# A change to a kernel

A Trainium2 kernel in raw Bass. Each change is traced through the code before it is run; then its result is given, and at the end why.

## The inputs

From the reference program:

~~~python
kernel_name = 'mk_cond_seq_d4_seqx_r4_3467d0'
~~~

The reference program's inputs, by name, type and shape:

~~~text
x: float32 [16, 256, 256]
cond_256: float32 [16, 64]
L0_cond_attn_gamma_w: float32 [256, 64]
L0_cond_attn_beta_w: float32 [256, 64]
L0_cond_W_q: float32 [256, 256]
L0_cond_W_k: float32 [256, 256]
L0_cond_W_v: float32 [256, 256]
L0_cond_W_o: float32 [256, 256]
L0_cond_attn_alpha_w: float32 [256, 64]
L0_cond_ffn_gamma_w: float32 [256, 64]
L0_cond_ffn_beta_w: float32 [256, 64]
L0_cond_gate_w: float32 [1024, 256]
L0_cond_hidden_w: float32 [1024, 256]
L0_cond_out_w: float32 [256, 1024]
L0_cond_out_b: float32 [256]
L0_cond_ffn_alpha_w: float32 [256, 64]
L1_cond_norm_w: float32 [256, 64]
L1_cond_up_w: float32 [2048, 256]
L1_cond_down_w: float32 [256, 1024]
L2_cond_Wd: float32 [128, 256]
L2_cond_bd: float32 [128]
L2_cond_Wu: float32 [256, 128]
L2_cond_bu: float32 [256]
L2_cond_Wdd: float32 [32768, 64]
L2_cond_bdd: float32 [32768]
L2_cond_Wdu: float32 [32768, 64]
L2_cond_bdu: float32 [32768]
L3_cond_weight: float32 [256]
L3_cond_bias: float32 [256]
L3_cond_lin_w: float32 [256, 64]
L3_cond_lin_b: float32 [256]
~~~

## The kernel

This version passes the check below. Parts that the changes do not touch are left out, as marked.

~~~python
from contextlib import ExitStack
import concourse.bass as bass
from concourse import mybir
F32 = mybir.dt.float32
F32R = mybir.dt.float32r
BF16 = mybir.dt.bfloat16
ALU = mybir.AluOpType
ACT = mybir.ActivationFunctionType
AX_X = mybir.AxisListType.X
P = 128
NB, T, D = 16, 256, 256
C = 64
DC = D // P
TT = T // P
H, DH = 16, 16
NPAIR = H // 2
# ... lines 17 to 29 left out
class Batch:
    def __init__(self, i, off=0):
        self.i, self.off = i, off
    def of(self, mul, add=0):
        return self.i * mul + (self.off * mul + add)
    def follows(self):
        return not isinstance(self.i, int) or self.i + self.off > 0
class Count:
    def __init__(self, sem, per=1):
        self.sem, self.per = sem, per
    def at(self, batch, k=None, back=0):
        return batch.of(self.per, (self.per if k is None else k) - back * self.per)
# ... lines 42 to 45 left out
def build(nc, xT, condT, w_cond, w_qkvT, w_oT, w_ghT, w_outT, out_b, w_upT, w_downT,
          w_hyper, head_rows, adapt_w, adapt_b, bd, bu, ln_w, ln_b, lin_b, ident_in, out):
    with ExitStack() as ctx:
        def sb(name, shape, dt=F32, stack=ctx):
            return stack.enter_context(nc.sbuf_tensor(name, shape, dt))
        def sem(name, per=1):
            return Count(ctx.enter_context(nc.semaphore(name)), per)
# ... lines 53 to 55 left out
        q_dram = nc.dram_tensor("q_dram", [H * DH, 2, T], F32, kind="Internal").ap()
        k_dram = nc.dram_tensor("k_dram", [H * DH, 2, T], F32, kind="Internal").ap()
# ... lines 58 to 72 left out
        with ExitStack() as early:
            w_raw = sb("w_raw", [P, 5, 2048], stack=early)
# ... lines 75 to 99 left out
        k_stack = sb("k_stack", [P, H, T], F32R)
        q_stack = sb("q_stack", [P, NPAIR, T], F32R)
        few_rows = sb("few_rows", [P, T])
        max_rows = few_rows[0:H, :].bitcast(F32R)
        zero_row = few_rows[32:32 + NPAIR, :]
        one_row = few_rows[64:64 + NPAIR, :]
        v_aug = sb("v_aug", [P, TT, H, 2 * DH])
# ... lines 107 to 114 left out
        first_rows, second_rows = few_rows[0:H // 2, :].bitcast(F32R), den_raw[0:H // 2, :].bitcast(F32R)
# ... lines 116 to 128 left out
            adapt_bias = sb("adapt_bias", [P, 512], stack=st)
# ... lines 130 to 150 left out
        raw = [(w_ghT[0:P, :], gh_hi[:, 0, :], gh_lo[:, 0, :]),
# ... lines 152 to 156 left out
        NRAW = len(raw)
        silu_g = sb("silu_g", [P, 2, T])
        act_f = sb("act_f", [P, 2, T])
# ... lines 160 to 185 left out
        qk_dram_w, stack_dma = sem("qk_dram_w", 32), sem("stack_dma", 16 * 14)
        h1_split, qkv_hi, qkv_lo = sem("h1_split", 2), sem("qkv_hi"), sem("qkv_lo")
        first_k_dma, x_ahead = sem("first_k_dma"), sem("x_ahead")
        max_dma = sem("max_dma", 32)
        par_f_dma, adapt_dma, out_dma = sem("par_f_dma", 16), sem("adapt_dma", 64), sem("out_dma", 16)
        n1_act, n1_pe, n1_dve = sem("n1_act", 3), sem("n1_pe"), sem("n1_dve", 6)
        n2_act, n2_pe, n2_dve, n2_hi = sem("n2_act", DC + 2), sem("n2_pe"), sem("n2_dve", 7), sem("n2_hi")
        n3_act, n3_pe, n3_dve, n3_hi, n3_lo = sem("n3_act", 3), sem("n3_pe"), sem("n3_dve", 4), sem("n3_hi", DC), sem("n3_lo", DC)
        n4_act, n4_pe, n4_dve = sem("n4_act", 2), sem("n4_pe", 2), sem("n4_dve", 5)
        q_mm, k_mm, v_mm = sem("q_mm"), sem("k_mm"), sem("v_mm", TT)
        qk_hi, qk_lo, v_ready = sem("qk_hi", 2), sem("qk_lo", 2), sem("v_ready", 2)
        max_mm, max_red = sem("max_mm", 16), sem("max_red", 16)
        max_t, max_row = sem("max_t"), sem("max_row")
        half_t, half_row, half_dma = sem("half_t"), sem("half_row"), sem("half_dma")
        s_mm, s_exp, pv_mm = sem("s_mm", 16), sem("s_exp", 16), sem("pv_mm", 4)
        den_act, o_dve, o_act = sem("den_act", 4), sem("o_dve", 16), sem("o_act", 2)
        n1_sum, n3_sum, n4_sum = sem("n1_sum"), sem("n3_sum"), sem("n4_sum", 2)
        wo_mm, x1_dve, x1_bias = sem("wo_mm", DC), sem("x1_dve", 2), sem("x1_bias", DC)
        g_mm, g_silu, g_dve, g_hi, g_lo = (sem(n, FC) for n in ("g_mm", "g_silu", "g_dve", "g_hi", "g_lo"))
        fo_mm, x2_dve = sem("fo_mm", FC), sem("x2_dve", DC)
        u_mm, u_gelu, u_dve = sem("u_mm", 8), sem("u_gelu", 8), sem("u_dve", 8)
        q_dve, qT_mm, qT_dve = sem("q_dve", 14), sem("qT_mm", 2), sem("qT_dve", 2)
        d_mm, y_dve, yT_mm, x3_dve, x2_cp = sem("d_mm", TT), sem("y_dve", 2), sem("yT_mm"), sem("x3_dve"), sem("x2_cp")
        adapt_w_ready, ad_mm, ad_h, au_mm, x4_dve = (sem("adapt_w_ready"), sem("ad_mm"), sem("ad_h"), sem("au_mm"),
                                                     sem("x4_dve", 2))
        y4_ln, x5_pool = sem("y4_ln"), sem("x5_pool", 4)
        t_qT, t_down, t_y, t_yT, t_x3, t_ad, t_adh, t_au, t_mean, t_xc, t_sq, t_var, t_ln, t_guess, t_mul = (
            sem(n) for n in ("t_qT", "t_down", "t_y", "t_yT", "t_x3", "t_ad", "t_adh", "t_au", "t_mean", "t_xc", "t_sq", "t_var",
                             "t_ln", "t_guess", "t_mul"))
        t_x4, t_newton, t_out = sem("t_x4", DC), sem("t_newton", 3), sem("t_out")
        t_part, t_out_dve = sem("t_part", TT * UC), sem("t_out_dve")
        TURN, DOWN = (0, 2), (1, 4)
        cond_in, cond_late, vec_in, small_in, qkv_in, wo_in = sem("cond_in"), sem("cond_late"), sem("vec_in"), sem("small_in"), sem("qkv_in"), sem("wo_in")
        raw_in = [sem(f"raw_in{i}") for i in range(NRAW)]
        down_in, cond_mm, cond_out, init_dma = sem("down_in"), sem("cond_mm"), sem("cond_out"), sem("init_dma")
# ... lines 221 to 227 stand in the diff
        hyper_out = [sem(f"hyper_out{i}") for i in range(4)]
        TABLE = 9 + 3 * DC
        EARLY = 6
        HYPER_DVE = (2, 12, 13)
        BESIDE = (1, 2, 4, 5, 7, 8)
        TERNARY = 4 + 3 * 4
        def rows(t):
            return t.rearrange("(c p) t -> p c t", p=P)
        def bat(b):
            return b.of(1)
        def batch_of(tensor, b):
            return tensor[bass.ds(bat(b), 1)].rearrange("o a b -> (o a) b")
        def cond_of(b, first, last):
            return cond_dram[:, bass.ds(bat(b), 1), first * DC:(last + 1) * DC].rearrange("p o k -> p (o k)")
        def hyper_load(eng, n):
            if n >= 3:
                eng.wait_ge(hyper_mm.sem, n - 2 if n < EARLY + 2 else n - 1)
            eng.dma_start(hyper[slot(n)][:], w_hyper[:, n * HYW:(n + 1) * HYW]).then_inc(landed(n)[0], 16)
        def hyper_store(eng, n):
            eng.dma_start(delta_dram[4 * n:4 * n + 4].rearrange("g r n -> (g r) n"), hyper_s[n % 4])\
                .then_inc(hyper_out[n % 4].sem, 16)
        def stack_k(eng, count):
            for a in range(2):
                even = slice(64 * a, 64 * a + 32, 2)
                odd = slice(64 * a + 1, 64 * a + 32, 2)
                third = slice(64 * a + 32, 64 * a + 64, 2)
                for rows_at, part in ((even, 0), (odd, 0), (third, 1)):
                    src = k_dram[:, part].rearrange("(m a r) n -> a r m n", a=2, r=DH)[a]
                    to = k_stack[rows_at].rearrange("r (m a) n -> r a m n", a=2)[:, a]
                    eng.dma_start(to.bitcast(F32), src).then_inc(count.sem, 16)
# ... lines 258 to 269 left out
        def starts(b):
            return b is not None and not b.follows()
        with nc.Block() as block:
            @block.sync
            def _(sp):
# ... lines 275 to 280 left out
                def write_qk(b):
                    for x, dram in enumerate((q_dram, k_dram)):
# ... lines 283 to 289 left out
                        sp.dma_start(dram.rearrange("(t p) l n -> p t (l n)", p=P),
                                     qk_split[:, x].rearrange("p t l n -> p t (l n)").bitcast(F32)).then_inc(qk_dram_w.sem, 16)
                def stack_qk(b):
# ... lines 293 to 296 left out
                    sp.wait_ge(qk_dram_w.sem, qk_dram_w.at(b))
# ... lines 298 to 315 left out
                def rows_half(src, half, done):
                    at = slice(half * (NPAIR // 2), (half + 1) * (NPAIR // 2))
                    for par in range(2):
                        sp.dma_start(q_stack[64 * par + 63:64 * par + 64, at, :].bitcast(F32), src[par:H // 2:2, :].bitcast(F32))\
                            .then_inc(done.sem, 16)
                def run(a, f, g, nxt):
# ... lines 322 to 351 left out
                    if starts(a):
                        sp.wait_ge(half_row.sem, 1)
                        sp.wait_ge(max_mm.sem, 8)
                        rows_half(first_rows, 0, half_dma)
                    if a:
# ... lines 357 to 360 left out
                        if not starts(a):
                            for par in range(2):
                                sp.dma_start(q_stack[64 * par + 63:64 * par + 64, :, :].bitcast(F32),
                                             max_rows[par:H:2, :].bitcast(F32)).then_inc(max_dma.sem, 16)
                    if starts(a):
                        rows_half(second_rows, 1, max_dma)
# ... lines 367 to 384 left out
                    if starts(a):
                        sp.dma_start(w_raw[:, 3, :], raw[3][0]).then_inc(raw_in[3].sem, 16)
# ... lines 387 to 447 left out
                sp.wait_ge(out_dma.sem, 16 * (NB + 1))
            @block.gpsimd
            def _(pool):
                def layer_out(b):
                    pool.wait_ge(adapt_dma.sem, adapt_dma.at(b))
                    pool.wait_ge(n4_dve.sem, n4_dve.at(b))
                    pool.tensor_tensor(xc[:], xc[:], y4[:].rearrange("p (o t) -> p o t", o=1).broadcast_to([P, DC, T]), ALU.mult)\
                        .then_inc(x5_pool.sem, 1)
                    pool.wait_ge(x5_pool.sem, x5_pool.at(b, 1))
                    pool.tensor_tensor(pool_idle, pool_idle, pool_idle, ALU.mult).then_inc(x5_pool.sem, 1)
                    for c in range(DC):
                        pool.tensor_scalar(xc[:, c, :], xc[:, c, :], neg_w2[:, c:c + 1], par_g[:, c:c + 1], ALU.mult, ALU.add)\
                            .then_inc(x5_pool.sem, 1)
                def sum_a(b):
                    pool.wait_ge(n1_act.sem, n1_act.at(b, 1))
                    pool.tensor_tensor(h1[:, 0, :], h1[:, 0, :], h1[:, 1, :], ALU.add).then_inc(n1_sum.sem, 1)
                def split_a(b):
                    pool.wait_ge(n1_dve.sem, n1_dve.at(b))
                    pool.tensor_tensor(pool_idle, pool_idle, pool_idle, ALU.mult)
                    pool.tensor_copy(h1_hi[:], h1[:]).then_inc(h1_split.sem, 1)
                    pool.wait_ge(h1_split.sem, h1_split.at(b, 1, back=2))
                    pool.tensor_tensor(h1_lo[:], h1[:], h1_hi[:].bitcast(F32), ALU.subtract).then_inc(h1_split.sem, 1)
                def sum_g(b):
                    pool.wait_ge(n3_act.sem, n3_act.at(b, 1))
                    pool.tensor_tensor(sq3[:, 0, :], sq3[:, 0, :], sq3[:, 1, :], ALU.add).then_inc(n3_sum.sem, 1)
                def sum_x(b):
                    pool.wait_ge(x4_dve.sem, x4_dve.at(b))
                    pool.tensor_tensor(adapt_h[:], x3[:, 0, :], x3[:, 1, :], ALU.add).then_inc(n4_sum.sem, 1)
                def sum_square_x(b):
                    pool.wait_ge(n4_act.sem, n4_act.at(b, 1))
# ... lines 478 to 487 stand in the diff
                            .then_inc(w_lo.sem, 1)
                def run(a, f, g, nxt):
                    if f:
                        for c in range(FC):
                            pool.wait_ge(g_hi.sem, g_hi.at(f, c + 1))
                            if f.follows() or c > 2:
                                pool.wait_ge(fo_mm.sem, fo_mm.at(f, c - 2))
                            pool.tensor_tensor(act_lo[:, c % 3, :], act_f[:, c % 2, :], act_hi[:, c % 3, :].bitcast(F32),
# ... lines 496 to 503 stand in the diff
                        if starts(g):
                            pool.wait_ge(table.sem, TABLE)
                            pool.wait_ge(consts.sem, 6)
                            pool.wait_ge(init_pool.sem, 1)
                        pool.wait_ge(adapt_dma.sem, adapt_dma.at(g))
                        pool.tensor_tensor(adapt[:], adapt[:], adapt_base[:], ALU.add).then_inc(adapt_w_ready.sem, 1)
                    if f and nxt:
                        split_a(nxt)
                    if g:
                        sum_x(g)
                    if f:
                        sum_g(f)
                    if g:
                        sum_square_x(g)
                        layer_out(g)
                def adapter_weights(b):
                    pool.wait_ge(adapt_dma.sem, adapt_dma.at(b))
                    pool.tensor_tensor(adapt[:], adapt[:], adapt_base[:], ALU.add).then_inc(adapt_w_ready.sem, 1)
                def drain(f, g):
                    for c in range(FC):
                        pool.wait_ge(g_hi.sem, g_hi.at(f, c + 1))
                        pool.wait_ge(fo_mm.sem, fo_mm.at(f, c - 2))
                        pool.tensor_tensor(act_lo[:, c % 3, :], act_f[:, c % 2, :], act_hi[:, c % 3, :].bitcast(F32),
                                           ALU.subtract).then_inc(g_lo.sem, 1)
                        if c == 0:
                            adapter_weights(g)
                    layer_out(g)
                    adapter_weights(f)
                pool.memset(pool_idle, 0.0).then_inc(init_pool.sem, 1)
                pool.memset(k_stack[:].bitcast(F32), 0.0).then_inc(init_pool.sem, 1)
                pool.wait_ge(init_dma.sem, 32)
                pool.wait_ge(qk_dram_w.sem, qk_dram_w.at(Batch(0)))
# ... lines 536 to 546 stand in the diff
                hyper_load(pool, 4)
                hyper_load(pool, 5)
                low_part(2)
                pool.wait_ge(stack_dma.sem, stack_dma.at(Batch(1), 16 * 8))
                for n in range(EARLY, EARLY + 2):
                    hyper_load(pool, n)
                whole(pool, run, drain)
            @block.tensor
            def _(pe):
                def mean(at, src):
                    for c in range(DC):
                        mm = pe.matmul(at, mean_w[:], src[:, c, :], start=(c == 0), stop=(c == DC - 1))
                    return mm
                def mean_of_sum(at, total):
                    return pe.matmul(at, mean_w[:], total, start=True, stop=True)
                def norm_a(b, summed=False):
                    pe.wait_ge(n1_act.sem, n1_act.at(b, 1))
                    if summed:
                        pe.wait_ge(n1_sum.sem, n1_sum.at(b, back=2))
                        mean_of_sum(bank[4][:, 0:T], h1[:, 0, :]).then_inc(n1_pe.sem, 1)
                    else:
                        mean(bank[4][:, 0:T], h1).then_inc(n1_pe.sem, 1)
                def in_parts(b):
                    return not isinstance(b.i, int) or b.i + b.off >= 2
                def qkv_terms(b):
                    if in_parts(b):
                        pe.wait_ge(h1_split.sem, h1_split.at(b, back=2))
                        pe.wait_ge(qkv_lo.sem, 1)
                        return [(w, h, c) for w, h in ((w_qkv_hi, h1_hi), (w_qkv_lo, h1_hi), (w_qkv_hi, h1_lo)) for c in range(DC)]
                    pe.wait_ge(n1_dve.sem, n1_dve.at(b))
                    return [(w_qkv, h1, c) for c in range(DC)]
# ... lines 578 to 616 left out
                def max_turn(b):
                    pe.wait_ge(max_red.sem, max_red.at(b))
                    for t in range(TT):
                        mm = pe.transpose(bank[0][0:H, t * P:(t + 1) * P], neg_max[:, t].rearrange("p m a -> p (m a)"), ident[:])
                    mm.then_inc(max_t.sem, 1)
                def half_turn(half, done):
# ... lines 623 to 625 left out
                    for t in range(TT):
                        mm = pe.transpose(bank[4][0:H // 2, half * T + t * P:half * T + (t + 1) * P],
# ... lines 628 to 630 left out
                def scores(b, h, nxt=None):
                    if h == 0 and starts(b):
                        pe.wait_ge(half_dma.sem, 32)
                    if h == 6 and starts(b):
                        pe.wait_ge(max_row.sem, max_row.at(b))
                    if h == (8 if starts(b) else 0):
                        pe.wait_ge(max_dma.sem, max_dma.at(b))
# ... lines 638 to 684 left out
                def ffn_out(b, c):
                    pe.wait_ge(g_lo.sem, g_lo.at(b, c + 1))
                    if c == 0:
                        pe.wait_ge(x1_dve.sem, x1_dve.at(b))
                        if starts(b):
                            pe.wait_ge(w_lo.sem, 12)
# ... lines 691 to 718 left out
                def up(b, n, last=False):
                    t, c = n // UC, n % UC
                    if n == 0:
                        if starts(b):
                            pe.wait_ge(w_lo.sem, 20)
# ... lines 724 to 756 left out
                        for t in range(TT):
                            mm = pe.transpose(halves(6)[:, m, t * P:(t + 1) * P], mlp_y[:, t, m * P:(m + 1) * P], ident[:])
                    mm.then_inc(yT_mm.sem, 1)
                def adapter_down(b):
                    pe.wait_ge(adapt_w_ready.sem, adapt_w_ready.at(b))
                    pe.wait_ge(x3_dve.sem, x3_dve.at(b))
                    for c in range(DC):
                        mm = pe.matmul(bank[7][:, 0:T], adapt[:, c * BN:(c + 1) * BN], x3[:, c, :], start=(c == 0), stop=(c == DC - 1))
                    mm.then_inc(ad_mm.sem, 1)
                def adapter_up(b):
                    pe.wait_ge(ad_h.sem, ad_h.at(b))
                    for m in range(DC):
                        mm = pe.matmul(halves(6)[:, m, :], adapt[:, 256 + m * P:256 + (m + 1) * P], adapt_h[:], start=True, stop=True)
                    mm.then_inc(au_mm.sem, 1)
                def ln_mean(b):
                    pe.wait_ge(n4_sum.sem, n4_sum.at(b, 1))
                    mean_of_sum(bank[7][:, 0:T], adapt_h[:]).then_inc(n4_pe.sem, 1)
                def ln_var(b):
                    pe.wait_ge(n4_sum.sem, n4_sum.at(b, 2))
                    mean_of_sum(bank[6][:, 0:T], sq4[:, 0, :]).then_inc(n4_pe.sem, 1)
                def hyper_product(n):
                    landed_sem, landed_value = landed(n)
                    pe.wait_ge(landed_sem, landed_value)
                    if n >= 2:
                        if n - 2 in HYPER_DVE:
                            pe.wait_ge(hyper_ev_dve.sem, by_dve(n - 2))
                        else:
                            pe.wait_ge(hyper_ev.sem, by_act(n - 2))
                    for j in range(4):
                        mm = pe.matmul(bank[6 + n % 2][32 * j:32 * j + 32, :], cond_t[:],
                                       hyper[slot(n)][:, j * 512:(j + 1) * 512], start=True, stop=True,
# ... lines 788 to 799 stand in the diff
                        if f and c < FC:
                            gate(f, c)
                        if g and c == 1:
                            q_turn(g, 0)
                        if g and c == 6:
                            q_turn(g, 1)
                        if a and c < FC - 1:
                            for n in maxima(c):
                                max_scores(a, n)
                        if a and c == FC - 1:
                            if starts(a):
                                half_turn(1, max_t)
                            else:
                                max_turn(a)
                        if starts(a) and c == 4:
                            pe.wait_ge(small_in.sem, 16 * 6)
                            half_turn(0, half_t)
                        if nxt and f and c == FC:
                            pe.wait_ge(g_dve.sem, g_dve.at(f, 7))
                            norm_a(nxt, summed=True)
                        if g and c == FC + 1:
                            mlp_down(g, 0)
                        if f and c >= 2:
                            ffn_out(f, c - 2)
                        if a and c == FC - 2:
                            max_scores(a, 15)
                        if starts(f) and c in BESIDE:
                            hyper_product(EARLY + BESIDE.index(c))
                    if a:
                        for h in range(0, 3):
                            scores(a, h)
# ... lines 831 to 835 left out
                    for t in range(4):
                        if a:
# ... lines 838 to 842 left out
                            if starts(a) and t == 2:
                                pe.wait_ge(ternary.sem, 2)
# ... lines 845 to 995 left out
                pe.wait_ge(ternary.sem, 1)
# ... lines 997 to 1000 left out
            def _(act):
# ... lines 1002 to 1019 left out
                def split_qk(b, second=False):
                    if second:
                        act.wait_ge(qk_dram_w.sem, qk_dram_w.at(b, back=1))
# ... lines 1023 to 1033 left out
                def max_row_out(b):
                    act.wait_ge(max_t.sem, max_t.at(b))
                    if b.follows():
                        act.wait_ge(max_dma.sem, max_dma.at(b, back=1))
                    act.activation(max_rows, bank[0][0:H, 0:T], ACT.Copy).then_inc(max_row.sem, 1)
                def half_row_out(half, src_done, to, done):
                    act.wait_ge(src_done.sem, 1)
                    act.activation(to, bank[4][0:H // 2, half * T:(half + 1) * T], ACT.Copy).then_inc(done.sem, 1)
                def exps(b, h):
                    act.wait_ge(s_mm.sem, s_mm.at(b, h + 1))
                    if h == 0:
                        act.wait_ge(qk_dram_w.sem, qk_dram_w.at(b if b.follows() else Batch(1)))
                    if h >= SLOTS:
                        act.wait_ge(pv_mm.sem, pv_mm.at(b, (h - SLOTS) // 4 + 1))
                    act.activation(probs[:, h % SLOTS], halves(SCORE_BANKS[h]), ACT.Exp, scale=float(H / D) ** 0.5).then_inc(s_exp.sem, 1)
# ... lines 1049 to 1056 left out
                def den_guess(b, u):
                    act.wait_ge(o_dve.sem, o_dve.at(b, 8 * u + 3))
                    act.activation(den_y[:], den[:], ACT.Ln).then_inc(den_act.sem, 1)
                    act.wait_ge(den_act.sem, den_act.at(b, 2 * u + 1))
                    act.activation(den_y[:], den_y[:], ACT.Exp, scale=-1.0).then_inc(den_act.sem, 1)
# ... lines 1062 to 1127 left out
                    act.wait_ge(n4_pe.sem, n4_pe.at(b))
                    if b.follows():
                        act.wait_ge(x5_pool.sem, x5_pool.at(b, 1, back=1))
                    act.activation(y4[:], bank[6][:, 0:T], ACT.Ln, bias=eps_ln).then_inc(y4_ln.sem, 1)
                    act.wait_ge(y4_ln.sem, y4_ln.at(b))
                    act.activation(y4[:], y4[:], ACT.Exp, scale=-0.5).then_inc(n4_act.sem, 1)
                def hyper_out_piece(n):
                    act.wait_ge(hyper_mm.sem, n + 1)
                    if n >= 4:
                        act.wait_ge(hyper_out[n % 4].sem, 16 * (n // 4))
                    act.activation(hyper_s[n % 4], bank[6 + n % 2][:], ACT.Copy, scale=0.1).then_inc(hyper_ev.sem, 1)
                    act.wait_ge(hyper_ev.sem, by_act(n))
                    hyper_store(act, n)
                def raw_load(n):
                    src, dst = raw[n][0], w_raw[:, n, :]
                    if len(src.shape) == 3:
                        dst = dst.rearrange("p (c n) -> p c n", n=D)
                    act.dma_start(dst, src).then_inc(raw_in[n].sem, 16)
                def high_part(n):
                    act.wait_ge(raw_in[n].sem, 16)
                    if n >= 3:
                        act.wait_ge(cond_mm.sem, 2)
                        act.wait_ge(ternary.sem, TERNARY)
                    act.activation(raw[n][1], w_raw[:, n, :], ACT.Copy).then_inc(w_hi.sem, 1)
                def run(a, f, g, nxt):
                    if f:
                        act.preload_act_table_set("silu_and_others")
                    for c in range(FC + 1):
                        if a and c == FC and not starts(a):
                            max_row_out(a)
# ... lines 1158 to 1163 stand in the diff
                        if f and c < FC:
                            silu(f, c)
                        if nxt and f and c == 1:
# ... lines 1167 to 1177 stand in the diff
                    if f:
                        act.preload_act_table_set("natural_log_exp_and_others")
                    if nxt and f:
                        guess_a(nxt)
                    if starts(f):
                        hyper_out_piece(11)
# ... lines 1184 to 1192 stand in the diff
                                hyper_out_piece(h // 8)
                    if a:
                        masked(a)
                    if f:
                        square_g(f)
                        for c in range(DC):
                            hi_g(f, c)
                    if a:
                        den_guess(a, 1)
                    if nxt and f:
                        split_qk(nxt)
                    if starts(f):
                        hyper_out_piece(14)
                        hyper_out_piece(15)
                    if starts(a):
                        hyper_out_piece(3)
                    if g:
                        square_x(g)
                    if a:
                        square_f(a)
                    if f:
                        guess_g(f)
                    if g:
                        guess_x(g)
                    if a:
                        guess_f(a)
                    if starts(a):
                        high_part(2)
                    if starts(f):
                        for s in range(4):
# ... lines 1223 to 1254 left out
                        if c == 2:
                            bias_x1(f)
                        if c >= 1:
                            act_high(f, c - 1)
                    act.preload_act_table_set("natural_log_exp_and_others")
                    square_x(g)
                    square_g(f)
                    for c in range(DC):
                        hi_g(f, c)
                    guess_x(g)
                    guess_g(f, 3)
                    act.preload_act_table_set("gelu_and_others")
                    for n in range(8):
                        gelu(f, n)
                    act.preload_act_table_set("natural_log_exp_and_others")
                    act.wait_ge(x5_pool.sem, x5_pool.at(g))
                    act.wait_ge(adapt_dma.sem, adapt_dma.at(f))
                    act.wait_ge(consts.sem, 6)
                    tail_square(0)
                    tail_square(1)
                    tail_guess(0)
                    tail_guess(1)
                    tail_out(0)
                    tail_out(1)
                act.preload_act_table_set("natural_log_exp_and_others")
                act.wait_ge(x_in_dma.sem, 32)
                square(h1[:], x_in[:], n1_act)
                act.wait_ge(consts.sem, 4)
                guess_a(Batch(0))
                split_qk(Batch(0))
                act.wait_ge(init_dve.sem, 4)
# ... lines 1286 to 1293 stand in the diff
                    act.activation(tanh_t[:, c, :], bank[5][:, (14 + c) * NB:(15 + c) * NB], ACT.Tanh,
                                   bias=lin_b_c[:, c:c + 1]).then_inc(tanh_act.sem, 1)
                act.preload_act_table_set("natural_log_exp_and_others")
# ... lines 1297 to 1302 stand in the diff
            def _(dve):
                def newton(b, y, n, eps, count, k, to=None):
                    v = bank[n][:, 0:T]
                    dve.scalar_tensor_tensor(v, v, eps, y[:], ALU.add, ALU.mult).then_inc(count.sem, 1)
                    dve.wait_ge(count.sem, count.at(b, k + 1))
                    dve.tensor_tensor(v, v, y[:], ALU.mult).then_inc(count.sem, 1)
                    dve.wait_ge(count.sem, count.at(b, k + 2))
                    to = y[:] if to is None else to
                    dve.scalar_tensor_tensor(to, v, 3.0, y[:], ALU.subtract, ALU.mult).then_inc(count.sem, 1)
                    dve.wait_ge(count.sem, count.at(b, k + 3))
                def wide(y):
                    return y.rearrange("p (o t) -> p o t", o=1).broadcast_to([P, DC, T])
                def norm_a(b, x=x_in):
                    dve.wait_ge(n1_act.sem, n1_act.at(b))
                    newton(b, y1, 4, EPS_RMS, n1_dve, 0, to=bank[4][:, 0:T])
                    dve.tensor_tensor(h1[:], x[:], wide(bank[4][:, 0:T]), ALU.mult).then_inc(n1_dve.sem, 1)
                def scaled_a(b):
                    dve.wait_ge(n1_dve.sem, n1_dve.at(b, 4))
                    for c in range(DC):
                        dve.tensor_scalar(h1[:, c, :], h1[:, c, :], par_a1[:, 0, c:c + 1], par_a1[:, 1, c:c + 1],
                                          ALU.mult, ALU.add).then_inc(n1_dve.sem, 1)
                def low_qk(b, only=(0, 1)):
                    for x in only:
                        dve.wait_ge(qk_hi.sem, qk_hi.at(b, x + 1))
                        dve.tensor_tensor(qk_split[:, x, :, 1, :], halves(x), qk_split[:, x, :, 0, :].bitcast(F32), ALU.subtract)\
                            .then_inc(qk_lo.sem, 1)
                def row_max(b, n):
                    pair, qt = n // 2, n % 2
                    dve.wait_ge(max_mm.sem, max_mm.at(b, n + 1))
                    if n == 0:
# ... lines 1333 to 1499 left out
                    m = bank[7][:, 0:T]
                    for c in range(DC):
                        dve.tensor_tensor(xc[:, c, :], x3[:, c, :], m, ALU.subtract).then_inc(n4_dve.sem, 1)
                def layer_norm(b):
                    dve.wait_ge(n4_act.sem, n4_act.at(b))
                    newton(b, y4, 6, EPS_LN, n4_dve, 2)
                def hyper_evict(n):
                    dve.wait_ge(hyper_mm.sem, n + 1)
                    if n >= 4:
                        dve.wait_ge(hyper_out[n % 4].sem, 16 * (n // 4))
                    dve.tensor_scalar(hyper_s[n % 4], bank[6 + n % 2][:], 0.1, None, ALU.mult).then_inc(hyper_ev_dve.sem, 1)
                def ternary_down(parts):
                    w_part = adapt_bias
                    down_all = down[:].rearrange("p c n -> p (c n)")
                    for n in parts:
                        part = slice(512 * n, 512 * (n + 1))
                        dve.wait_ge(ternary.sem, 4 + 3 * n)
                        dve.tensor_scalar(w_part[:], w_down[:, part], w_rec, MAGIC, ALU.mult, ALU.add).then_inc(ternary.sem, 1)
                        dve.wait_ge(ternary.sem, 5 + 3 * n)
                        dve.tensor_scalar(w_part[:], w_part[:], MAGIC, 1.0, ALU.subtract, ALU.min).then_inc(ternary.sem, 1)
                        dve.wait_ge(ternary.sem, 6 + 3 * n)
                        dve.tensor_scalar(down_all[:, part], w_part[:], -1.0, None, ALU.max).then_inc(ternary.sem, 1)
                def ternary_scale():
                    dve.wait_ge(abs_mm.sem, 1)
                    dve.tensor_scalar(w_mean, bank[3][:, 511:512], 1.0 / (F * D), 1e-5, ALU.mult, ALU.max).then_inc(ternary.sem, 1)
                    dve.wait_ge(ternary.sem, 2)
                    dve.reciprocal(w_rec, w_mean).then_inc(ternary.sem, 1)
                    dve.wait_ge(ternary.sem, 3)
                    dve.reciprocal(down_scale[:], w_rec).then_inc(ternary.sem, 1)
                    dve.wait_ge(table.sem, TABLE)
# ... lines 1530 to 1535 stand in the diff
                            row_max(a, 15)
                        if f:
                            gated(f, c)
                        if a and c < FC - 1:
                            for n in maxima(c):
# ... lines 1541 to 1546 stand in the diff
                            dve.tensor_tensor(w_qkv_lo[:], w_qkv[:], w_qkv_hi[:].bitcast(F32), ALU.subtract).then_inc(qkv_lo.sem, 1)
                        if g and c == 2:
                            q_turned(g, 0)
                    if g:
# ... lines 1551 to 1560 stand in the diff
                        scaled_y(g)
                    if nxt and f:
                        scaled_a(nxt)
                    if f:
                        residual_2(f)
                    if g:
                        residual_3(g)
                    if a:
                        normalise(a, 0, g)
                    if starts(f):
                        hyper_evict(12)
                    if a:
                        normalised(a, 0)
                    if starts(f):
                        hyper_evict(13)
                    if g:
                        residual_4(g)
                    if a:
                        normalise(a, 1)
                    if starts(a):
                        hyper_evict(2)
                    if a:
                        normalised(a, 1)
                    if g:
                        centre(g)
                    if nxt and f:
# ... lines 1587 to 1592 stand in the diff
                        low_g(f)
                        norm_g(f)
                    if g:
                        layer_norm(g)
                    if a:
                        norm_f(a)
                    for n in range(8):
                        if f:
                            gated_u(f, n)
                            if n >= UC:
                                quantise[n - UC](f, 0)
                        if a and n == 0:
                            normed_f(a)
                        if a and n == 1:
                            scaled_f(a)
                        if a and n == 2:
                            low_f(a)
                def tail_part(b, n):
                    t, c = n // UC, n % UC
                    dve.wait_ge(u_dve.sem, u_dve.at(b, n + 1))
                    dve.tensor_reduce(q_part[:, t, c:c + 1], act_u[:, t, c * UW:(c + 1) * UW], AX_X, ALU.max,
                                      apply_absolute_value=True).then_inc(t_part.sem, 1)
                def tail_max(b, t):
                    dve.wait_ge(t_part.sem, UC * (t + 1))
                    dve.tensor_reduce(q_max[:, t:t + 1], q_part[:, t], AX_X, ALU.max).then_inc(q_dve.sem, 1)
                def tail_out(t):
                    dve.wait_ge(t_mul.sem, t + 1)
                    dve.tensor_scalar(xc[:, 1, half(t)], xc[:, 1, half(t)], neg_w2[:, 1:2], par_g[:, 1:2], ALU.mult, ALU.add)\
                        .then_inc(t_out_dve.sem, 1)
                def tail_qT(t):
                    dve.wait_ge(qT_mm.sem, qT_mm.at(Batch(NB - 1), t + 1))
                    dve.tensor_scalar(q_T[:, t].rearrange("p c n -> p (c n)"), bank[TURN[t]][:].bitcast(BF16), -128.0, None, ALU.max)\
                        .then_inc(t_qT.sem, 1)
                def tail_y(t):
                    dve.wait_ge(t_down.sem, t + 1)
                    dve.tensor_scalar(mlp_y[:, t, :], bank[DOWN[t]][:, 0:D], q_back[:, t:t + 1], None, ALU.mult).then_inc(t_y.sem, 1)
                def tail_x3(t):
                    dve.wait_ge(t_yT.sem, t + 1)
                    dve.tensor_tensor(x3[:, :, half(t)], bank[TURN[t]][:, 0:D].rearrange("p (c n) -> p c n", n=P),
                                      x2_new[:, :, half(t)], ALU.add).then_inc(t_x3.sem, 1)
                def tail_relu(t):
                    dve.wait_ge(t_ad.sem, t + 1)
                    dve.tensor_scalar(adapt_h[:, half(t)], bank[DOWN[t]][:, 0:P], bd_c[:], 0.0, ALU.add, ALU.max)\
                        .then_inc(t_adh.sem, 1)
                def tail_x4(t):
                    dve.wait_ge(t_au.sem, t + 1)
                    for c in range(DC):
                        dve.scalar_tensor_tensor(x3[:, c, half(t)], bank[TURN[t]][:, c * P:(c + 1) * P], bu_c[:, c:c + 1],
                                                 x3[:, c, half(t)], ALU.add, ALU.add).then_inc(t_x4.sem, 1)
                def wide_half(y):
                    return y.rearrange("p (o t) -> p o t", o=1).broadcast_to([P, DC, P])
# ... lines 1644 to 1734 left out
                dve.tensor_reduce(w_abs, w_down, AX_X, ALU.add, apply_absolute_value=True).then_inc(ternary.sem, 1)
# ... lines 1736 to 1807 left out
~~~

## The check

Each version is built for the chip and then run in the instruction-level simulator with its race detector on. The run must end, and the outputs must be finite and agree with the reference within bounds. A version can fail by a data race, a semaphore race, a deadlock, NaN or inf, wrong values, a read of memory that it has not written, or a refusal by the build. The simulator fills memory that was never written with NaN and refuses most reads of bytes that still belong to an earlier tile.

## Change 1, to the kernel above

~~~diff
--- before.py
+++ after.py
@@ -221,7 +221,7 @@
         blank, consts, init_dve, init_pool = sem("blank"), sem("consts"), sem("init_dve"), sem("init_pool")
         par_ready = sem("par_ready")
         tanh_act, table, ternary, abs_mm = sem("tanh_act"), sem("table"), sem("ternary"), sem("abs_mm")
-        w_hi, w_hi_dve, w_lo = sem("w_hi"), sem("w_hi_dve"), sem("w_lo")
+        w_hi, w_lo = sem("w_hi"), sem("w_lo")
         hyper_in = [sem(f"hyper_in{i}") for i in range(3)]
         hyper_late = [sem(f"hyper_late{i}") for i in range(2)]
         hyper_mm, hyper_ev, hyper_ev_dve = sem("hyper_mm"), sem("hyper_ev"), sem("hyper_ev_dve")
@@ -478,10 +478,7 @@
                     pool.tensor_tensor(sq4[:, 0, :], sq4[:, 0, :], sq4[:, 1, :], ALU.add).then_inc(n4_sum.sem, 1)
                 def low_part(n, quarters=range(4)):
                     _, hi, lo = raw[n]
-                    if n == 1:
-                        pool.wait_ge(w_hi_dve.sem, 1)
-                    else:
-                        pool.wait_ge(w_hi.sem, n + 1 if n < 1 else n)
+                    pool.wait_ge(w_hi.sem, n + 1)
                     for q in quarters:
                         part = slice(512 * q, 512 * (q + 1))
                         pool.tensor_tensor(lo[:, part], w_raw[:, n, part], hi[:, part].bitcast(F32), ALU.subtract)\
@@ -496,8 +493,8 @@
                                                ALU.subtract).then_inc(g_lo.sem, 1)
                             if nxt and c == 2:
                                 sum_a(nxt)
-                            if starts(f) and 3 <= c <= 6:
-                                low_part(3, (c - 3,))
+                            if starts(f) and 4 <= c <= 7:
+                                low_part(3, (c - 4,))
                     if starts(f):
                         low_part(4)
                     if g:
@@ -536,11 +533,12 @@
                 stack_k(pool, first_k_dma)
                 pool.wait_ge(stack_dma.sem, stack_dma.at(Batch(0), 16 * 8))
                 pool.wait_ge(first_k_dma.sem, 16 * 6)
+                low_part(0, (0, 2))
+                pool.wait_ge(half_dma.sem, 32)
                 hyper_load(pool, 0)
-                low_part(0)
-                pool.wait_ge(half_dma.sem, 32)
+                low_part(0, (1, 3))
+                pool.wait_ge(max_dma.sem, max_dma.at(Batch(0)))
                 hyper_load(pool, 1)
-                pool.wait_ge(max_dma.sem, max_dma.at(Batch(0)))
                 hyper_load(pool, 2)
                 low_part(1)
                 hyper_load(pool, 3)
@@ -788,12 +786,12 @@
                                        tile_position=(0, 32 * j))
                     mm.then_inc(hyper_mm.sem, 1)
                 def run(a, f, g, nxt):
+                    if starts(g):
+                        pe.wait_ge(ternary.sem, TERNARY)
                     if starts(f):
                         pe.wait_ge(abs_mm.sem, 1)
-                        pe.wait_ge(ternary.sem, TERNARY)
                         pe.wait_ge(cond_out.sem, 16)
-                        pe.wait_ge(w_hi.sem, 1)
-                        pe.wait_ge(w_hi_dve.sem, 1)
+                        pe.wait_ge(w_hi.sem, 2)
                         pe.wait_ge(w_lo.sem, 8)
                         pe.wait_ge(small_in.sem, 16 * 6)
                     for c in range(FC + 2):
@@ -1158,6 +1156,7 @@
                         if starts(a) and c == FC:
                             high_part(0)
                             half_row_out(0, half_t, first_rows, half_row)
+                            high_part(1)
                             half_row_out(1, max_t, second_rows, max_row)
                         if f and c >= 1:
                             act_high(f, c - 1)
@@ -1167,11 +1166,11 @@
                             square_a(nxt)
                         if f and c == 2:
                             bias_x1(f)
-                        if starts(f) and c in (2, 4):
-                            high_part(2 + c // 2)
+                        if starts(f) and c in (3, 5):
+                            high_part(2 + (c + 1) // 2 - 1)
                         if starts(f) and c == 0:
                             raw_load(4)
-                        if starts(f) and c == 3:
+                        if starts(f) and c == 2:
                             act.activation(w_qkv_hi[:], w_qkv[:], ACT.Copy).then_inc(qkv_hi.sem, 1)
                         if starts(f) and c in BESIDE[:5]:
                             hyper_out_piece(EARLY + BESIDE.index(c))
@@ -1184,9 +1183,11 @@
                     for t in range(4):
                         for h in range(4 * t, 4 * t + 4):
                             if a:
-                                if h == H - 1:
+                                if h == H - 1 and a.follows():
                                     den_guess(a, 0)
                                 exps(a, h)
+                                if h == H - 1 and not a.follows():
+                                    den_guess(a, 0)
                             if starts(a) and h == 3:
                                 raw_load(2)
                             if starts(a) and h in (7, 13):
@@ -1286,8 +1287,6 @@
                 copy_v(Batch(0))
                 square_a(Batch(1), x1)
                 guess_a(Batch(1))
-                act.wait_ge(qk_dram_w.sem, qk_dram_w.at(Batch(0)))
-                raw_load(0)
                 act.wait_ge(cond_mm.sem, 2)
                 act.wait_ge(vec_in.sem, 64)
                 for c in range(DC):
@@ -1297,6 +1296,7 @@
                 split_qk(Batch(1), second=True)
                 act.wait_ge(stack_dma.sem, stack_dma.at(Batch(0), 16 * 8))
                 act.wait_ge(first_k_dma.sem, 16 * 6)
+                raw_load(0)
                 raw_load(1)
                 whole(act, run, drain)
             @block.vector
@@ -1530,6 +1530,7 @@
                 def run(a, f, g, nxt):
                     if starts(f):
                         dve.wait_ge(consts.sem, 6)
+                    if starts(g):
                         dve.wait_ge(ternary.sem, TERNARY)
                     for c in range(FC):
                         if a and c == FC - 1:
@@ -1541,6 +1542,8 @@
                                 row_max(a, n)
                         if g and 1 <= c <= 4:
                             quantise[c - 1](g, 1)
+                        if starts(f) and c in (0, 1):
+                            ternary_down((c + 2,))
                         if starts(f) and c == 5:
                             dve.wait_ge(qkv_hi.sem, 1)
                             dve.wait_ge(v_mm.sem, v_mm.at(Batch(1)))
@@ -1551,10 +1554,7 @@
                         q_turned(g, 1)
                     if starts(a):
                         ternary_scale()
-                        ternary_down((0, 1))
-                        dve.wait_ge(raw_in[1].sem, 16)
-                        dve.tensor_copy(raw[1][1], w_raw[:, 1, :]).then_inc(w_hi_dve.sem, 1)
-                        ternary_down((2, 3))
+                        ternary_down((0,))
                     if nxt and f:
                         norm_a(nxt)
                     if g:
@@ -1587,6 +1587,8 @@
                         low_qk(nxt, (0,))
                     if a:
                         residual_1(a)
+                    if starts(a):
+                        ternary_down((1,))
                     if nxt and f:
                         low_qk(nxt, (1,))
                     if f:
~~~

### Trace

1. The hunks, in order.
 - Semaphores: `w_hi_dve` goes.
 - `low_part`: one wait, `w_hi >= n + 1`.
 - Pool `run`: `low_part(3)` quarters move from c = 3..6 to c = 4..7.
 - Pool prologue: part 0 is split into quarters (0,2) and (1,3) around `half_dma`, `hyper_load(0)` and `max_dma`.
 - PE `run`: the `TERNARY` wait moves from `starts(f)` to `starts(g)`; `w_hi >= 2` replaces two waits.
 - ACT `run`: `high_part(1)` is added at c == FC; parts 3 and 4 move to c = 3, 5; `w_qkv_hi` moves to c = 2.
 - ACT heads: `den_guess(a, 0)` comes after `exps(a, 15)` for the first batch.
 - ACT prologue: `raw_load(0)` moves after the stack waits and loses its `qk_dram_w` wait.
 - DVE: the `TERNARY` wait moves to `starts(g)`; `ternary_down` is spread over four places; the copy of part 1 goes.

2. Is every use of `w_hi_dve` gone? It was declared once, incremented by DVE, and waited on by Pool and PE. All four are removed in the printed lines. No build error follows from a missing name there.

3. Do the new `w_hi` counts name the right parts? ACT issues `high_part(0)` and `high_part(1)` at c == FC of the first run, `high_part(2)` at the end of that run, then f with c = 3 gives 2 + 2 - 1 = 3 and c = 5 gives 2 + 3 - 1 = 4. The values are 1, 2, 3, 4, 5. `low_part(n)` waits for n + 1, so 1..5. PE's `w_hi >= 2` covers parts 0 and 1, the two that the gate needs beside `w_lo >= 8`. One engine increments, with increments on the instructions themselves, and ScalarE is strict FIFO. The count closes.

4. Is `w_lo` still right? Part 0 gives 2 + 2 = 4, part 1 gives 8, part 2 gives 12, part 3 gives 16 over c = 4..7, and part 4 gives 20. PE waits for 8, 12 and 20. The quarters of part 0 run 0, 2, 1, 3, but nobody waits on a value below 8. The last quarter needs c = 7 < FC; `g_dve.at(f, 7)` awaited at c == FC agrees with FC = 8. Closed.

5. Can Pool block in its prologue? `low_part(0, (0, 2))` waits on `w_hi >= 1`, from ACT's `high_part(0)`, which needs `raw_in[0]`. ACT issues `raw_load(0)` after `stack_dma >= 128` and `first_k_dma >= 96`. Pool issues its six `first_k_dma` copies before its own wait, so those arrive. Next Pool waits for `half_dma >= 32`: SP sends it after `half_row`, from ACT directly after `high_part(0)`. No Pool product lies on that route.

6. Then `max_dma >= 32`. SP's `rows_half(second_rows, 1, max_dma)` gives 2 x 16 = 32 after the second row output. ACT reaches `half_row_out(1, max_t, ...)` after the new `high_part(1)`, which needs `raw_in[1]`, loaded by ACT itself. `max_t` comes from PE's `half_turn(1)` at c == FC - 1, before any scores. `hyper_load(0)` is a little later than before, and `hyper_load(1)` follows the same `max_dma` wait as before. PE's first score needs `half_dma`, not a hyper piece. No cycle.

7. Is `raw_load(0)` less ordered now? The removed wait was `qk_dram_w.at(Batch(0))` = 32. The new place is behind `stack_dma >= 128` for batch 0, and `stack_qk` itself waits for `qk_dram_w` before its copies; Pool waits on it before its own. Both new waits therefore include the old one. A full completion count means landed data, as the Trainium skill's DMA page says. Closed.

8. Does `high_part(1)` have its bytes? It waits for `raw_in[1] >= 16` and reads `w_raw[:, 1, :]`; `low_part(1)` waits for 2. The old DVE writer had also passed `table.sem`; whether `gh_hi[:, 1, :]` shares bytes with table inputs stands in lines left out. `high_part(0)` already writes the neighbouring half at this place with no table wait.

9. Ternary values. The reduce gives 1, the scale gives 2, 3, 4, part 0 gives 7 (first run, before `normalise`), part 1 gives 10 (after `residual_1`), part 2 gives 13 (f, c = 0), and part 3 gives 16 (c = 1). Waits for part n are 4 + 3n, 5 + 3n, 6 + 3n: for n = 2 these are 10, 11, 12. All are met in DVE's own order. The reused `w_part` is rewritten only after the previous part's third increment is awaited, so the same-engine hazard closes.

10. Who needs `TERNARY` = 16? ACT's `high_part(3)` at c = 3 waits for it. DVE reaches 16 at c = 1 after `gated(f, 1)`, which needs ACT's `silu(f, 1)`, issued before c = 3. PE's gates 0 and 1 no longer wait on `TERNARY`. No cycle. In `run` the products that read `down` belong to g (`mlp_down`), and PE now waits at `starts(g)`, before `q_turn` and the first `mlp_down`. Data readiness closes.

11. Did the old PE wait guard anything by sharing? Through `gate` it held back `silu(f, 0)` and `raw_load(4)` at c = 0. If `w_down` were `w_raw[:, 4, :]`, or `adapt_bias` shared bytes with `silu_g` or `act_f`, parts 2 and 3 would now race. The lines that place `w_down` and close `st` are left out. What is printed is that `high_part(n >= 3)` has its own `TERNARY` wait, which fits `w_down` lying under the high parts 3 and 4; that wait still stands, and low parts 3 and 4 follow by `w_hi`. The question remains open but is not shown as a fault.

12. Pool at c = 4 waits `w_hi >= 4`, set by ACT at c = 3. ACT's `high_part(3)` at c = 3 itself waits for `raw_in[3]`, `cond_mm` and `TERNARY`, none from Pool. The `act_lo` at c = 4 already needs `g_hi` 5, set at ACT c = 5. Closed.

13. `w_qkv_hi` at c = 2: its reader at DVE c = 5 waits `qkv_hi >= 1`. It is only earlier by one trip; the source `w_qkv` is only read. What its destination held before is in lines left out.

14. Does `exps(a, 15)` before `den_guess(a, 0)` hang? `exps(15)` needs `s_mm` 16 and `pv_mm` of an earlier group. `den_guess(0)` needs `o_dve` 3. A cycle needs a score or product up to head 15 to wait for DVE's normalised first half. Those PE waits are left out. `exps(8..14)` already precede the guess, so only what `exps(15)` itself waits for is newly involved. `den_act` values stay 1, 2, 3, 4, since `den_guess(a, 1)` still comes later. Nothing printed closes a cycle.

15. DVE in the first run: `hyper_evict(2)` comes before `ternary_down((1,))`, and PE's `ternary >= 2` at t == 2 is met by `ternary_scale`. Fewer ternary operations stand in front of `normalise`. `ternary_down` reads SBUF only and touches no bank.

16. Weighing. Counts, readiness and queue order close everywhere they are printed. The riskiest access is `ternary_down((2,))` and `((3,))` beside the first gates. Its consumer closes by PE's `TERNARY` wait at `starts(g)`, and its likely overwriter by the wait inside `high_part`. The rest of the risk is unseen sharing in step 11 and the unseen score waits in step 14. The forecast is a pass.

Verdict before the run: it passes the check (chance of passing: 69 in 100).

### Result

The version failed with a data race.

~~~text
RaceCondition: Single-core race (core 0)
WRITE(adapt_bias) without proper synchronization with prior op WRITE(act_f) which is DVE instruction #97, but this WRITE is only synchronized with DVE instructions through #96.
Prior Instruction I-4625 : DVE TensorTensor wait:S[g_silu]>=1 out=[dt.float32@act_f_set:[[512, 128], [1, 256]]] in=[dt.float32@bank4_set+256:[[512, 128], [1, 256]], dt.float32@silu_g_set:[[512, 128], [1, 256]]] op=AluOpType.mult  update:S[g_dve]++1
Current Instruction I-4634 : DVE TensorScalarPtr wait:S[ternary]>=10 out=[dt.float32@adapt_bias_set:[[512, 128], [1, 512]]] in=[dt.float32@w_early_set+3072:[[4096, 128], [1, 512]], dt.float32@w_stats_set+2:[[3, 128], [1, 1]], 12582912] op0=AluOpType.mult reverse0=False op1=AluOpType.add reverse1=False apply_transpose=False is_tensor_scalar_addr=False is_scalar_tensor_tensor=False is_tensor_tensor_scan=False negate_second_output=False  update:S[ternary]++1
~~~

## Trying a fix

Step 11 raised exactly this sharing and left it open. `adapt_bias` lies on `act_f`: at `ternary>=10`, part 2's first write (I-4634) follows `gated(f, 0)` (I-4625, DVE #97) unordered. A wait would still overwrite the live `act_f`, so parts 2 and 3 must precede the gates.

~~~diff
--- before.py
+++ after.py
@@ -1543,6 +1543,4 @@
                         if g and 1 <= c <= 4:
                             quantise[c - 1](g, 1)
-                        if starts(f) and c in (0, 1):
-                            ternary_down((c + 2,))
                         if starts(f) and c == 5:
                             dve.wait_ge(qkv_hi.sem, 1)
@@ -1589,5 +1587,5 @@
                         residual_1(a)
                     if starts(a):
-                        ternary_down((1,))
+                        ternary_down((1, 2, 3))
                     if nxt and f:
                         low_qk(nxt, (1,))
~~~

Parts 2 and 3 follow part 1 in the first run, where part 1 already ran. The counts still go 10, 13, 16. The gates of the next run likely wait for `scaled_f` and `low_f`, which DVE issues later, so `silu_g` and `act_f` are written afterwards. No new cross-engine wait arises. The remaining risk is a hidden fault later in that run, such as the earlier `w_qkv_hi` copy, or unseen sharing. A pass is likely. Chance of passing: 77 in 100.

The patched version passed the check.

The passing run confirms that ending all four parts before the first gate cures the fault; the patched version was not run on a chip. It gives up placing parts 2 and 3 among the gates, but keeps part 1's later place. "must precede the gates" is too strong: free scratch would also serve. That the gates wait for `scaled_f` and `low_f` was a guess at left-out lines, marked "likely". No run tested the other hunks alone.

## Why change 1 failed

The rule comes from the message: on VectorE, a write over bytes of an earlier write by the same engine needs a wait or an explicit drain that covers that write. Before the change all four parts came before the first gate, with `TERNARY` awaited at `starts(f)`. A chip could be harmed too (not run): even in VectorE's FIFO order the scratch would land on a live product that Pool still reads as `act_f[:, c % 2, :]`, and no printed wait holds it back.

The trace in hindsight. Step 11 asked the right question and left it open, because the lines that place the tensors are left out. The printed indentation answers part of it. `adapt_bias = sb(..., stack=st)` stands one level deeper than `raw = [...]`, which suggests that the scope of `st` has ended before `act_f = sb("act_f", [P, 2, T])` is allocated, and its bytes may be reused. The exact addresses are not printed.

Step 16 then closed the access with the PE wait at `starts(g)` and the wait in `high_part`. The first protects readers of `down`, the second guards ACT's high parts; neither orders the scratch of DVE against `act_f`. Step 9 checked `w_part` only against itself and concluded that the hazard closes.

Step 5 left out SP's wait for `max_mm.sem, 8` before `rows_half`, without effect on the result. Step 6 was wrong to say that `hyper_load(1)` follows the same `max_dma` wait as before: in the passing kernel it came after the `half_dma` wait and before the `max_dma` wait. This too had no part in the failure. Nor had the slip in step 1, which counts `max_dma` among what the two halves of part 0 stand around: that wait comes after both halves.

To carry over. When scratch work moves later, list every tensor that work writes, and check a scratch tensor from a closed allocation scope against tensors allocated afterwards and written or read around the new place.
